# A change to a kernel

A Trainium2 kernel in raw Bass. Each change is traced through the code before it is run; then its result is given, and at the end why.

## The inputs

From the reference program:

~~~python
kernel_name = 'mk_lm_tower_d1_tok_ids256_r4_2f75c2'
~~~

The reference program's inputs, by name, type and shape:

~~~text
x: int32 [2, 1024]
L0_tok_emb_byte: float32 [64, 64]
L0_tok_hash_tables: float32 [4, 1024, 64]
L0_tok_Wq: float32 [64, 64]
L0_tok_bq: float32 [64]
L0_tok_conv_w: float32 [64, 1, 4]
L0_tok_conv_b: float32 [64]
L0_tok_Win: float32 [132, 128]
L0_tok_b_in: float32 [128]
L0_tok_Wg: float32 [128, 32]
L0_tok_bg: float32 [32]
L0_tok_Wi: float32 [128, 32]
L0_tok_bi: float32 [32]
L0_tok_Wo: float32 [32, 128]
L0_tok_bo: float32 [128]
L0_tok_ln_g: float32 [128]
L0_tok_ln_b: float32 [128]
L0_tok_mlp_w: float32 [3, 128, 128]
L0_tok_mlp_b: float32 [3, 128]
L0_tok_Wout: float32 [128, 64]
L0_tok_bout: float32 [64]
L0_attn_ln_gamma: float32 [64]
L0_attn_ln_beta: float32 [64]
L0_attn_Wq: float32 [64, 64]
L0_attn_bq: float32 [64]
L0_attn_Wk: float32 [64, 64]
L0_attn_bk: float32 [64]
L0_attn_Wv: float32 [64, 64]
L0_attn_bv: float32 [64]
L0_attn_Wpos: float32 [64, 64]
L0_attn_bpos: float32 [64]
L0_attn_Wo: float32 [64, 64]
L0_attn_bo: float32 [64]
L0_attn_u_bias: float32 [1, 4, 1, 16]
L0_attn_v_bias: float32 [1, 4, 1, 16]
L0_ffn_Wr: float32 [64, 8]
L0_ffn_br: float32 [8]
L0_ffn_W1: float32 [8, 64, 64]
L0_ffn_b1: float32 [8, 64]
L0_ffn_g1: float32 [8, 64]
L0_ffn_be1: float32 [8, 64]
L0_ffn_m1: float32 [8, 64]
L0_ffn_v1: float32 [8, 64]
L0_ffn_W2: float32 [8, 64, 64]
L0_ffn_b2: float32 [8, 64]
L0_ffn_g2: float32 [8, 64]
L0_ffn_be2: float32 [8, 64]
L0_ffn_m2: float32 [8, 64]
L0_ffn_v2: float32 [8, 64]
L0_ffn_Wo: float32 [8, 64, 64]
L0_ffn_bo: float32 [8, 64]
~~~

## The kernel

This version passes the check below. Parts that the changes do not touch are left out, as marked.

~~~python
from contextlib import ExitStack
import numpy as np
import concourse.bass as bass
from concourse import mybir
F32 = mybir.dt.float32
BF16 = mybir.dt.bfloat16
I32 = mybir.dt.int32
U32 = mybir.dt.uint32
ALU = mybir.AluOpType
ACT = mybir.ActivationFunctionType
AX = mybir.AxisListType
P = 128
B, T = 2, 1024
NT = T // P
NC = 2
CT = T // NC
TC = CT // P
V = 64
E = 64
H = 128
SS = 32
NW = 4
WINDOWS = (2, 4, 8, 16)
OFFSETS = (1, 2, 4, 8)
BASE, MOD = 257, 1024
KC = 4
SCH = 32
NQ = 4
QT = T // NQ
QG = QT // SCH
NL = 3
NH, HD = 4, 16
REL = 30
NR = 2 * REL + 1
HALF = 64
LPAD = HALF + 1
PW = 192
WIN = 192
EDGE = 32
NP6 = 96
NE, NPAIR = 8, 4
EPS_LN, EPS_BN = 1e-5, 1e-3
RING = 12
EXPERT_UNITS = tuple(b * NC + c for c in range(NC) for b in range(B))
LAG = 3
QKG = ((0, 0), (0, 1), (1, 0), (0, 2), (2, 0), (1, 1))
UNITS = B * NC
STEPS = 16
EARLY = 4
LAST = UNITS * NPAIR
NORMS = ((0, 1), (2,), (3,))
PROLOGUE = (
    ("windows", 0, 0), ("hidden", 0, 0), ("windows", 0, 1), ("hidden", 0, 1), ("tail", 0, 0), ("tail", 0, 1),
    ("tail", 0, 2), ("windows", 1, 0), ("tail", 0, 3), ("hidden", 1, 0), ("windows", 1, 1), ("tail", 0, 4), ("tail", 0, 5),
    ("tail", 0, 6), ("hidden", 1, 1), ("tail", 0, 7), ("tail", 0, 8), ("setup", 0, 0), ("setup", 0, 1), ("tail", 1, 0),
    ("setup", 0, 2), ("setup", 0, 3), ("tail", 1, 1), ("setup", 0, 4), ("tail", 1, 2), ("setup", 0, 5), ("tail", 1, 3),
    ("setup", 0, 6), ("tail", 1, 4))
SLOT = STEPS * UNITS
BESIDE = {k: (("tail", 1, 5 + k),) for k in range(4)} | {4 + k: (("setup", 1, k),) for k in range(7)} | {
    SLOT - 3: (("norm", 0, 0),), SLOT - 2: (("norm", 0, 1),), SLOT: (("norm", 0, 2),),
    SLOT + 1: (("route", 0, 1),), SLOT + 2: (("route", 0, 2),), SLOT + 3: (("route", 0, 3),),
    SLOT + 4: (("first", 0),), SLOT + 5: (("relu", 0), ("first", 1))} | {
    SLOT + 6 + 2 * g: (("relu", g + 1), ("second", g), *((("third", g - 1),) if g else ())) for g in range(EARLY)} | {
    SLOT + 7 + 2 * g: (("out", g), ("mix", g), ("first", g + 2)) for g in range(EARLY)} | {
    SLOT + 15: (("norm", 1, 0),), SLOT + 16: (("norm", 1, 1),), SLOT + 18: (("norm", 1, 2),)}
EPILOGUE = (
    ("weigh", 3, 6), ("weigh", 3, 7), ("kept", 3), ("relu", 5), ("second", 4), ("third", 3), ("combine", 0), ("out", 4),
    ("mix", 4), ("finish", 3, 0), ("finish", 3, 1), ("first", 6), ("relu", 6), ("second", 5), ("third", 4), ("out", 5),
    ("mix", 5), ("finish", 3, 2), ("finish", 3, 3), ("first", 7), ("relu", 7), ("finish", 3, 4), ("norm", 2, 0),
    ("second", 6), ("third", 5), ("out", 6), ("mix", 6), ("norm", 2, 1), ("first", 8), ("relu", 8), ("second", 7),
    ("out", 7), ("mix", 7), ("third", 6), ("first", 9), ("relu", 9), ("second", 8), ("third", 7), ("combine", 1),
    ("out", 8), ("norm", 2, 2), ("first", 10), ("relu", 10), ("second", 9), ("out", 9), ("route", 1, 1), ("first", 11),
    ("relu", 11), ("second", 10), ("out", 10), ("route", 1, 2), ("first", 12), ("relu", 12), ("second", 11), ("out", 11),
    ("route", 1, 3), *((what, g) for g in range(8, 12) for what in ("mix", "third")), ("combine", 2),
    *(step for g in range(12, LAST) for step in (
        *((("first", g + 1), ("relu", g + 1)) if g + 1 < LAST else ()), ("second", g), ("out", g), ("mix", g),
        *((("third", g - 1),) if g > 12 else ()))),
    ("third", LAST - 1), ("combine", 3))
FINISH = (4, 5, 6, 8, 9)
def order():
    steps = list(PROLOGUE)
    for t in range(STEPS * (UNITS + 1) + LAG):
        if t < STEPS * UNITS:
            steps.append(("maxima", *divmod(t, STEPS)))
        e = t - STEPS - LAG
        if e >= 0:
            steps.append(("exps", *divmod(e, STEPS)))
            u, k = divmod(e - 4, STEPS)
            if u >= 0 and k % 2 == 0:
                steps.append(("weigh", u, k // 2))
            u, k = divmod(e - STEPS, STEPS)
            if u >= 0 and k == 3:
                steps.append(("kept", u))
            if u >= 0 and k in FINISH:
                steps.append(("finish", u, FINISH.index(k)))
        u = (t + 1 - LAG) // STEPS - 1
        if t == STEPS * (u + 1) + LAG - 1 and 0 <= u < UNITS:
            steps.append(("rows", u))
        steps += BESIDE.get(t, ())
    return (*steps, *EPILOGUE)
def tower_bank(b):
    return 0 if b else 4
def max_bank(u):
    return 0 if u else 4
def f2_bank(g):
    return 2 if g < 12 or g % 2 else 6
def norm_units(i):
    return range(NC) if i < B else NORMS[i - B]
def normed(i):
    return sum(len(norm_units(k)) for k in range(i))
def constants():
    power = [1]
    for _ in range(max(WINDOWS) - 1):
        power.append(power[-1] * BASE % MOD)
    band = np.zeros((P, 2, NW, P), np.float32)
    for k, w in enumerate(WINDOWS):
        for j in range(w):
            for t in range(P):
                src = t - j
                band[src % P, 0 if src >= 0 else 1, k, t] = power[j]
    n = np.arange(NR, dtype=np.float32)[:, None]
    div = np.exp(np.arange(0, E, 2, dtype=np.float32) * np.float32(-np.log(10000.0) / E)).astype(np.float32)
    ang = n * div
    enc = np.stack([np.sin(ang), np.cos(ang)], axis=-1).reshape(NR, E).astype(np.float32)
    heads = (np.arange(E)[:, None] // HD == np.arange(NH)[None, :]).astype(np.float32)
    start = (np.arange(QT) % SCH == 0).astype(np.float32)
    pair = (np.arange(NE)[:, None, None] == 2 * np.arange(NPAIR)[None, :, None] + np.arange(P)[None, None, :] // E)
    return {
        "band": band.reshape(P, -1),
        "ident": np.eye(P, dtype=np.float32),
        "encT": np.ascontiguousarray(enc.T),
        "heads": heads,
        "start": np.broadcast_to(start, (P, QT)).copy(),
        "pair": pair.astype(np.float32).reshape(NE, NPAIR * P),
        "iota": np.arange(P, dtype=np.float32)[:, None],
    }
PACK128 = (("mlp", NL * H), ("wg", SS), ("wi", SS), ("wout", E), ("wo4", H), ("fwo", NPAIR * E), ("start", QT))
PACK64 = (("winh", H), ("aqk", 2 * E), ("av", E), ("wpos", E), ("encT", NR), ("ao", E), ("wr", NE), ("w1", NE * E),
          ("heads", NH))
COLS = (("b_in", 1), ("ln_g", 1), ("ln_b", 1), ("mlp_b", NL), ("bg", 1), ("bi", 1), ("conv_b", 1), ("gamma", 1),
        ("beta", 1), ("bqk", 1), ("u", 1), ("v", 1), ("bpos", 1), ("bo", 1), ("convw", KC // 2), ("f1", 5 * NPAIR), ("f2", 5 * NPAIR))
ROWS = (("bq", E), ("bout", E), ("bv", E), ("ao_b", E), ("br", NE))
def spans(pack):
    at, out = 0, {}
    for name, n in pack:
        out[name] = (at, at + n)
        at += n
    return out, at
S128, N128 = spans(PACK128)
S64, N64 = spans(PACK64)
SCOL, NCOL = spans(COLS)
SROW, NROW = spans(ROWS)
def tower(nc, a):
    with ExitStack() as ctx:
        def sb(name, shape, dt=F32):
            return ctx.enter_context(nc.sbuf_tensor(name, shape, dt))
        made = {}
        def sem(name):
            if name not in made:
                made[name] = ctx.enter_context(nc.semaphore(name))
            return made[name]
        ps = ctx.enter_context(nc.psum_tensor("ps", [P, 8, 512], F32))
        bank = [ps[:, i, :] for i in range(8)]
        w128, w64, cols, rows = sb("w128", [P, N128]), sb("w64", [P, N64]), sb("cols", [P, NCOL]), sb("rows", [P, NROW])
        ident, band = sb("ident", [P, P]), sb("band", [P, 2, NW, P])
        emb3 = sb("emb3", [E, V + H + E])
        iota, pair = sb("iota", [P, 1]), sb("pair", [P, NPAIR, P])
        xi, xf = sb("xi", [B * NT, P], I32), sb("xf", [B * NT, P])
        xcol = sb("xcol", [P, B, NT + 1])
        hi32 = sb("hi32", [P, NW, B * NT], I32)
        idx = sb("idx", [P, NW, B * NT], I32)
        prob = sb("prob", [P, RING, CT])
        probf = prob[:].rearrange("p r t -> p (r t)")
        emb = probf[:, 0:B * NT * NW * E].rearrange("p (n k e) -> p n k e", k=NW, e=E)
        onehot = probf[0:V + NW, B * NT * NW * E:B * NT * NW * E + B * T]
        gtab = sb("gtab", [V + NW, H])
        qtab = sb("qtab", [V, E])
        cdiag = sb("cdiag", [P, KC // 2, E])
        posb = sb("posb", [P, NH, NR])
        prod = sb("prod", [P, TC, NW, E])
        sc, sm = sb("sc", [P, TC, NW]), sb("sm", [P, TC])
        hf = sb("hf", [P, TC, E])
        hfT = sb("hfT", [P, B, KC - 1 + T])
        cf = sb("cf", [E, CT])
        hT = sb("hT", [H, B * T])
        scan = sb("scan", [P, 6, QT])
        th, ga, gd, d0, d1, cum = (scan[:, i, :] for i in range(6))
        nstart = sb("nstart", [P, QT])
        cw, aw = sb("cw", [P, QT]), sb("aw", [P, QT])
        ends = sb("ends", [P, 2, QG])
        endsf = sb("endsf", [SS, NQ, 2, QG])
        carry = sb("carry", [SS, 1 + NQ * QG])
        carryq = sb("carryq", [P, QG])
        bnc, bns = sb("bnc", [P, NC, TC, 6]), sb("bns", [P, NC, TC, 2])
        rs, rt, rv = sb("rs", [P, NT]), sb("rt", [P, NT]), sb("rv", [P, NT])
        xn = sb("xn", [P, NC, TC, H])
        act_s = sb("act_s", [H, NC, CT])
        qsc, qbi, vbi, bgh = sb("qsc", [P, 1]), sb("qbi", [P, 1]), sb("vbi", [E, 1]), sb("bgh", [P, 1])
        htok = sb("htok", [P, B * NT, E])
        prodf = prod[:].rearrange("p n k e -> p (n k e)")
        la, lb = (prodf[:, i * NT * E:(i + 1) * NT * E].rearrange("p (n e) -> p n e", e=E) for i in range(2))
        lc = sb("lc", [P, NT])
        states = band[:].rearrange("p a k t -> p (a k t)")
        lnT = sb("lnT", [P, B * T])[:]
        qk32 = act_s[:].rearrange("p c t -> p (c t)")
        hfTf = hfT[:].rearrange("p b t -> p (b t)")
        qv, wT = hfTf[:, 0:T], hfTf[:, T:2 * T]
        fin = hT[:, 0:B * NT * E].rearrange("p (n e) -> p n e", e=E)
        ctxs, ctxT = hT[:, B * NT * E:B * NT * E + CT], hT[0:E, B * NT * E + CT:B * NT * E + 2 * CT]
        part = [sb(f"part{i}", [P, T], BF16) for i in range(3)]
        qst, kst = sb("qst", [P, B, NH, T], BF16), sb("kst", [P, B, NH, T], BF16)
        vt = sb("vt", [P, B, NT, NH, 32])
        pad = probf.rearrange("p (c n h w) -> p c n h w", c=NC, n=TC, h=NH)
        bias = sb("bias", [P, B, NT, NH, WIN])
        pend = sb("pend", [P, B, NT, NH, 2])
        mx = sb("mx", [P, B, NT, NH, 3])
        junk = sb("junk", [P, 2, WIN], BF16)
        tv = sb("tv", [P, 3, TC, NH])
        tr = sb("tr", [P, 3, TC, NH])
        tp = sb("tp", [P, 3, 3, TC, NH], BF16)
        identb = sb("identb", [P, P], BF16)
        den = sb("den", [P, TC, NH])
        xnf = xn[:].rearrange("p c n h -> p (c n h)")
        ctxn = xnf[:, 0:TC * E].rearrange("p (n e) -> p n e", e=E)
        rw = xnf[:, TC * E:TC * (E + NE)].rearrange("p (n e) -> p n e", e=NE)
        rwf = rw.rearrange("p n e -> p (n e)")
        w2bd = scan[:, 0:2, :].rearrange("p a (b t) -> p (a b) t", t=P)
        fsc, fbi = sb("fsc", [P, 2, NPAIR]), sb("fbi", [P, 2, NPAIR])
        bo8 = sb("bo8", [NE, E])
        rwm = sb("rwm", [P, TC])
        ff = [bias[:, b, 0:TC].rearrange("p n h w -> p (n h w)")[:, k * CT:(k + 1) * CT] for b in range(B)
              for k in range(TC * NH * WIN // CT)]
        f1, f3 = ff[0:2], ff[6:6 + NPAIR]
        f2 = (ff[2], ff[3], act_s[:, 0, :], act_s[:, 1, :])
        wbc = ((ff[4], ff[5], ff[10], ff[11]), [sb(f"wbc1_{p}", [P, CT])[:] for p in range(NPAIR)])
        spare = bias[:, 1].rearrange("p n h w -> p (n h w)").bitcast(I32)
        xrep, xsh = spare[0:V + NW, 0:B * T], spare[0:V + NW, B * T:2 * B * T]
        def c128(name):
            return w128[:, S128[name][0]:S128[name][1]]
        def c64(name, n=E):
            return w64[0:n, S64[name][0]:S64[name][1]]
        def col(name, i=0, n=P):
            return cols[0:n, SCOL[name][0] + i:SCOL[name][0] + i + 1]
        def row(name, *mid):
            r = rows[:, SROW[name][0]:SROW[name][1]]
            for k in mid:
                r = r.rearrange("p (o n) -> p o n", o=1).to_broadcast([P, k, r.shape[-1]])
            return r
        def padding(c, at, to, of):
            rows_ = pad[:, c].rearrange("p n h w -> p (n h) w")
            return rows_[:, :, at:to], rows_[:, :, of:of + 1].to_broadcast([P, TC * NH, to - at])
# ... lines 252 to 255 left out
            def load(name, dst, src):
                sp.dma_start(dst, src).then_inc(sem(name), 16)
# ... lines 258 to 280 left out
                def stack(parts):
                    for i in parts:
                        sp.wait_ge(sem(f"part_out{i}"), 16 * (b + 1))
                        for g, pair_ in enumerate(QKG):
                            for side, st in enumerate((qst, kst)):
                                if pair_[side] == i:
                                    load(f"stacked{b}", st[HD * g:HD * g + HD, b, :, :],
                                         a["parts"][b, i, side].rearrange("h d t -> d h t"))
# ... lines 289 to 312 left out
        def _(pool):
            def after(ins, name, n):
                ins.then_inc(sem(name), 1)
                pool.wait_ge(sem(name), n)
# ... lines 317 to 328 left out
            after(nc.gpsimd.memset(kst[NP6:P, :, :, :], 1.0), "st_set", 1)
            after(nc.gpsimd.memset(vt[:, :, :, :, HD:32], 0.0), "vt_zero", 1)
            after(nc.gpsimd.memset(vt[:, :, :, :, HD:HD + 1], 1.0), "st_set", 2)
            after(nc.gpsimd.memset(mx[:], -3.0e38), "st_set", 3)
            n_corners = 0
# ... lines 334 to 345 left out
        def _(act):
            def af(out, in_, func, done, **kw):
                nc.scalar.activation(out, in_, func, **kw).then_inc(sem(done), 1)
            act.wait_ge(sem("ld_w"), 16 * 4)
            def windows(b, c):
                i = b * NC + c
                act.wait_ge(sem("sc_shift"), i + 1)
                af(sc[:].rearrange("p n k -> p (n k)"), sc[:].rearrange("p n k -> p (n k)"), ACT.Exp, "sc_exp",
                   scale=E ** -0.5)
# ... lines 355 to 392 left out
            def square(i):
                act.wait_ge(sem("centered"), i + 1)
                n = len(norm_units(i)) * TC
                af(lb[:, 0:n].rearrange("p n e -> p (n e)"), la[:, 0:n].rearrange("p n e -> p (n e)"), ACT.Square,
                   "squared")
# ... lines 398 to 428 left out
            def exps(u, j):
                if u == 0 and j == 0:
                    act.wait_ge(sem("corners"), 2 * UNITS)
                    for c in range(NC):
                        act.wait_ge(sem(f"skew_out{c}"), 16 * B)
                for e in (2 * (STEPS * u + j), 2 * (STEPS * u + j) + 1):
                    act.wait_ge(sem("pe_s"), e + 1)
                    if e >= RING:
                        act.wait_ge(sem("pe_pv"), (e - RING) // NH + 1)
                    af(prob[:, e % RING, :], bank[4 + e % 2], ACT.Exp, "exp")
            def rows(u):
                act.wait_ge(sem("pe_rows"), u + 1)
                c, b = divmod(u, B)
                for h in range(NH):
                    af(qst[NP6:NP6 + 9, b, h, c * CT:(c + 1) * CT], bank[6][32 * h:32 * h + 9, :], ACT.Copy, "rows_in")
            def kept(u):
                act.wait_ge(sem("pe_pv"), NT * (u + 1))
                if u:
                    act.wait_ge(sem("pe_ctx"), u)
                af(ctxs, bank[7], ACT.Copy, "ctxs")
            def finish(u, k):
                if k == 2:
                    act.wait_ge(sem("pe_ctxnT"), u + 1)
                    af(ctxT, bank[6][0:E, :], ACT.Copy, "ctxT")
            def norm_step(j, k):
                if k == 0:
                    square(B + j)
                elif k == 2:
                    for m, u in enumerate(NORMS[j]):
                        act.wait_ge(sem("pe_lnT"), normed(B + j) + m + 1)
                        c, b = divmod(u, B)
                        t0 = b * T + c * CT
                        af(lnT[0:E, t0:t0 + CT], bank[6 if j else m][0:E, :], ACT.Copy, "lnT")
            def route(c, k):
                if k == 1:
                    act.wait_ge(sem("rw_shift"), c + 1)
                    af(rwf, rwf, ACT.Exp, "rw_exp")
                elif k == 2:
                    act.wait_ge(sem("pe_wT"), c + 1)
                    af(wT[0:NE, c * CT:(c + 1) * CT], bank[4 * c + 3][0:NE, :], ACT.Copy, "wT")
                elif k == 3:
                    for p in range(NPAIR):
                        act.wait_ge(sem("pe_wbc"), c * NPAIR + p + 1)
                        af(wbc[c][p], bank[4 * c + p % 2], ACT.Copy, "wbc")
            def first_activation(g):
                p = g % NPAIR
                if g == 0:
                    act.wait_ge(sem("fcols"), 1)
                act.wait_ge(sem("pe_f1"), g + 1)
                if g >= 2:
                    act.wait_ge(sem("pe_f2"), g - 1)
                af(f1[g % 2], bank[g % 2], ACT.Relu, "f1", scale=fsc[:, 0, p:p + 1], bias=fbi[:, 0, p:p + 1])
            def second_activation(g):
                p = g % NPAIR
                act.wait_ge(sem("pe_f2"), g + 1)
                if g >= 4:
                    act.wait_ge(sem("f3"), g - 3)
                af(f2[g % 4], bank[f2_bank(g)], ACT.Relu, "f2", scale=fsc[:, 1, p:p + 1], bias=fbi[:, 1, p:p + 1])
            steps = {"windows": windows, "hidden": hidden, "tail": tail, "setup": setup, "exps": exps, "rows": rows,
                     "kept": kept, "finish": finish, "norm": norm_step, "route": route, "relu": first_activation,
                     "out": second_activation}
            for what, *at in order():
# ... lines 491 to 493 left out
        def _(dve):
            n_chain = [0]
            v = nc.vector
            def link(ins):
                n_chain[0] += 1
                ins.then_inc(sem("dve_chain"), 1)
                dve.wait_ge(sem("dve_chain"), n_chain[0])
            def rsqrt(x, n):
                y, t = rs[:, 0:n], rt[:, 0:n]
                link(v.tensor_scalar(t.bitcast(I32), x.bitcast(I32), 1, None, ALU.logical_shift_right))
                link(v.tensor_scalar(y.bitcast(I32), t.bitcast(I32), -1.0, float(0x5F3759DF), ALU.mult, ALU.add))
                for _ in range(3):
                    link(v.scalar_tensor_tensor(t, y, -0.5, y, ALU.mult, ALU.mult))
                    link(v.tensor_tensor(t, t, x, ALU.mult))
                    link(v.scalar_tensor_tensor(y, t, 1.5, y, ALU.add, ALU.mult))
# ... lines 509 to 648 left out
            def views(i):
                m = len(norm_units(i))
                return (m * TC, la[:, 0:m * TC].rearrange("p (b n) e -> p b n e", b=m),
                        lc[:, 0:m * TC].rearrange("p (b n) -> p b n", b=m),
                        lambda x: x[:, 0:m * TC].rearrange("p (b n o) -> p b n o", b=m, o=1).to_broadcast([P, m, TC, E]))
            def center(i, h):
                n, la4, lc2, over = views(i)
                if i:
                    dve.wait_ge(sem("pe_lnT"), normed(i))
                link(v.tensor_reduce(lc2, h, AX.X, ALU.add))
                link(v.tensor_scalar(lc[:, 0:n], lc[:, 0:n], 1.0 / E, None, ALU.mult))
                v.tensor_tensor(la4, h, over(lc), ALU.subtract).then_inc(sem("centered"), 1)
            def scale(i, twice):
                dve.wait_ge(sem("squared"), i + 1)
                dve.wait_ge(sem("centered"), i + 1)
                n, la4, _, over = views(i)
                link(v.tensor_reduce(lc[:, 0:n], lb[:, 0:n], AX.X, ALU.add))
                x = rv[:, 0:n]
                if twice:
                    link(v.tensor_scalar(x, lc[:, 0:n], (1.0 + EPS_LN) / E, EPS_LN + EPS_LN ** 2, ALU.mult, ALU.add))
                else:
                    link(v.tensor_scalar(x, lc[:, 0:n], 1.0 / E, EPS_LN, ALU.mult, ALU.add))
                rsqrt(x, n)
                v.tensor_tensor(la4, la4, over(rs), ALU.mult).then_inc(sem("ln"), 1)
            def setup(b, k):
# ... lines 674 to 678 left out
                elif k == 4:
# ... lines 680 to 689 left out
                    dve.wait_ge(sem("st_set"), 3)
                    v.tensor_tensor(vt[:, b, :, :, 0:HD], bank[tower_bank(b) + 2].rearrange("p (n h d) -> p n h d", n=NT, h=NH),
                                    rows[:, SROW["bv"][0]:SROW["bv"][1]].rearrange("p (o h d) -> p o h d", o=1, h=NH)
                                    .to_broadcast([P, NT, NH, HD]), ALU.add).then_inc(sem("vt"), 1)
                elif k == 5:
                    dve.wait_ge(sem("pe_far"), b + 1)
                    v.tensor_copy(pend[:, b].rearrange("p n h f -> p (n h f)"), bank[tower_bank(b) + 3][:, 0:NT * NH * 2]
                                  ).then_inc(sem("far"), 1)
            def region_max(u, j):
                c, b = divmod(u, B)
                if j == 0:
                    dve.wait_ge(sem(f"biased{b * NC + c}"), 16 * 2)
# ... lines 702 to 721 left out
            def max_rows(u):
                c, b = divmod(u, B)
                ns = slice(c * TC, (c + 1) * TC)
                far, m3 = pend[:, b, ns], mx[:, b, ns]
# ... lines 726 to 739 left out
            def normalize(u):
                dve.wait_ge(sem("pe_ctx"), u + 1)
                t4 = bank[6].rearrange("p (n h d) -> p n h d", n=TC, h=NH)
                link(v.reciprocal(den[:], t4[:, :, :, HD]))
                for n in range(TC):
                    v.tensor_tensor(ctxn[:, n].rearrange("p (h d) -> p h d", h=NH), t4[:, n, :, 0:HD],
                                    den[:, n].rearrange("p (h o) -> p h o", o=1).to_broadcast([P, NH, HD]),
                                    ALU.mult).then_inc(sem("ctxn"), 1)
            def residual(u):
                c, b = divmod(u, B)
                h = htok[:, (b * NC + c) * TC:(b * NC + c + 1) * TC, :]
                link(v.tensor_tensor(h, h, row("ao_b", TC), ALU.add))
                dve.wait_ge(sem("pe_ao"), u + 1)
                v.tensor_tensor(h, h, bank[6][:, 0:TC * E].rearrange("p (n e) -> p n e", n=TC), ALU.add
                                ).then_inc(sem("htok"), 1)
            def finish(u, k):
                if k == 1:
                    normalize(u)
                elif k == 4:
                    residual(u)
            def norm_step(j, k):
                if k == 0:
                    units = NORMS[j]
                    c, b = divmod(units[0], B)
                    dve.wait_ge(sem("htok"), B + units[-1] + 1)
                    h = htok[:].rearrange("p (b m) e -> p b m e", b=B)[:, b:b + len(units), c * TC:(c + 1) * TC, :]
                    center(B + j, h)
                elif k == 1:
                    scale(B + j, False)
            def route(c, k):
                if k == 1:
                    dve.wait_ge(sem("pe_r"), c + 1)
# ... lines 772 to 782 left out
            def combine(e):
                u = EXPERT_UNITS[e]
                dve.wait_ge(sem("pe_f3"), NPAIR * (e + 1))
                v.tensor_tensor(fin[:, u * TC:(u + 1) * TC, :], htok[:, u * TC:(u + 1) * TC, :],
                                bank[3][:, 0:TC * E].rearrange("p (n e) -> p n e", n=TC), ALU.add
                                ).then_inc(sem("fin"), 1)
            def mix(g):
                e, p = divmod(g, NPAIR)
                dve.wait_ge(sem("wbc"), NPAIR * (e // B) + p + 1)
                dve.wait_ge(sem("f2"), g + 1)
                if e:
                    dve.wait_ge(sem("pe_f3"), g - NPAIR + 1)
                v.tensor_tensor(f3[p], f2[g % 4], wbc[e // B][p], ALU.mult).then_inc(sem("f3"), 1)
            steps = {"windows": windows, "tail": tail, "setup": setup, "maxima": region_max, "finish": finish,
                     "norm": norm_step, "route": route, "mix": mix, "combine": combine}
            for what, *at in order():
                if what in steps:
                    steps[what](*at)
        @block.tensor
        def _(pe):
            mm = nc.tensor.matmul
            def tr_(out, in_, n=P):
                return nc.tensor.transpose(out, in_, ident[0:n, 0:n])
            pe.wait_ge(sem("ld_ident"), 16)
            pe.wait_ge(sem("xf"), 1)
            tr_(bank[0][:, 0:B * NT], xf[:], B * NT).then_inc(sem("pe_x"), 1)
            pe.wait_ge(sem("ld_band"), 16)
            pe.wait_ge(sem("xcol"), 1)
            for k in range(NW):
                o = bank[1][:, k * B * NT:(k + 1) * B * NT].rearrange("p (b n) -> p b n", b=B)
                mm(o, band[:, 0, k, :], xcol[:, :, 1:NT + 1], start=True, stop=False)
                last = mm(o, band[:, 1, k, :], xcol[:, :, 0:NT], start=False, stop=True)
            last.then_inc(sem("pe_hash"), 1)
            pe.wait_ge(sem("ld_emb"), 32)
            mm(bank[2][0:V, 0:H + E], emb3[:, 0:V], emb3[:, V:V + H + E], start=True, stop=True)
            pe.wait_ge(sem("ld_w"), 16 * 4)
            mm(bank[2][0:E, 256:256 + NR], c64("wpos"), c64("encT"), start=True, stop=True).then_inc(sem("pe_tab"), 1)
            pe.wait_ge(sem("tab"), 18)
            pe.wait_ge(sem("onehot"), 2)
            def windows(b, c):
                i = b * NC + c
                for q in ((0, 1) if i == 0 else (i + 1,) if i + 1 < B * NC else ()):
                    if q >= 2:
                        pe.wait_ge(sem("sc_shift"), q - 1)
                    for n in range(TC):
                        t0 = (q * TC + n) * P
                        last = mm(bank[q % 2 * 2][:, n * E:(n + 1) * E], onehot[0:V, t0:t0 + P], qtab[:], start=True, stop=True)
                    last.then_inc(sem("pe_q"), 1)
            def hidden(b, c):
                i = b * NC + c
                if i:
                    pe.wait_ge(sem("h0"), i)
                mm(bank[3], gtab[:], onehot[:, i * CT:(i + 1) * CT], start=True, stop=False)
                pe.wait_ge(sem("hf"), i + 1)
                for n in range(TC):
                    for half in range(2):
                        last = mm(bank[1][E * half:E * half + E, n * P:(n + 1) * P], hf[:, n, :], ident[:],
                                  start=True, stop=True)
                last.then_inc(sem("pe_hfT"), 1)
                pe.wait_ge(sem("hfT"), 2 * (i + 1))
                for j in range(KC // 2):
                    last = mm(bank[1][0:E, :], cdiag[:, j, :], hfT[:, b, c * CT + 2 * j:c * CT + 2 * j + CT],
                              start=(j == 0), stop=(j == KC // 2 - 1))
                last.then_inc(sem("pe_conv"), 1)
                pe.wait_ge(sem("cf"), i + 1)
                mm(bank[3], c64("winh"), cf[:], start=False, stop=True).then_inc(sem("pe_h0"), 1)
            def tail(b, k):
                if k == 0:
                    pe.wait_ge(sem("h0"), NC * (b + 1))
                    if b:
                        pe.wait_ge(sem("sc_shift"), NC * B)
                    for o, w in ((0, "wg"), (QT, "wi")):
                        for q in range(NQ):
                            last = mm(bank[tower_bank(b)][SS * q:SS * q + SS, o:o + QT], c128(w),
                                      hT[:, b * T + q * QT:b * T + (q + 1) * QT], start=True, stop=True)
                    last.then_inc(sem("pe_gd"), 1)
                elif k == 1:
                    pe.wait_ge(sem("ends"), b + 1)
                    for q in range(NQ):
                        last = mm(bank[tower_bank(b) + 2][0:SS, q * 2 * QG:(q + 1) * 2 * QG], ident[:, SS * q:SS * q + SS],
                                  ends[:].rearrange("p a g -> p (a g)"), start=True, stop=True)
                    last.then_inc(sem("pe_ends"), 1)
                elif k == 2:
                    pe.wait_ge(sem("carry"), b + 1)
                    for q in range(NQ):
                        last = mm(bank[tower_bank(b) + 2][SS * q:SS * q + SS, 128:128 + QG], ident[0:SS, 0:SS],
                                  carry[:, q * QG:(q + 1) * QG], start=True, stop=True)
                    last.then_inc(sem("pe_carry"), 1)
                elif k == 3:
                    pe.wait_ge(sem("h_bo"), b + 1)
                    pe.wait_ge(sem("states"), NQ * (b + 1))
                    for c in range(NC):
                        for n in range(TC):
                            t0 = c * CT + n * P
                            o = bank[tower_bank(b) + 2 + c][:, n * H:(n + 1) * H]
                            mm(o, hT[:, b * T + t0:b * T + t0 + P], ident[:], start=True, stop=False)
                            last = mm(o, states[:, t0:t0 + P], c128("wo4"), start=False, stop=True)
                        last.then_inc(sem("pe_y"), 1)
                elif k == 4:
                    for c in range(NC):
                        i = b * NC + c
                        pe.wait_ge(sem("xn"), TC * (i + 1))
                        for n in range(TC):
                            last = tr_(bank[tower_bank(b) + c][:, n * P:(n + 1) * P], xn[:, c, n, :])
                        last.then_inc(sem("pe_xnT"), 1)
                elif k < 5 + NL:
                    l = k - 5
                    for c in range(NC):
                        i = b * NC + c
                        if l:
                            pe.wait_ge(sem("mlp_add"), (b * NL + l - 1) * NC + c + 1)
                        else:
                            pe.wait_ge(sem("hn"), i + 1)
                        mm(bank[tower_bank(b) + 2 - 2 * (l % 2) + c], c128("mlp")[:, l * H:(l + 1) * H], hT[:, i * CT:(i + 1) * CT],
                           start=True, stop=True).then_inc(sem("pe_mlp"), 1)
                else:
                    pe.wait_ge(sem("mlp_add"), NL * NC * (b + 1))
                    for n in range(NT):
                        last = mm(bank[tower_bank(b)][:, n * E:(n + 1) * E], hT[:, b * T + n * P:b * T + (n + 1) * P], c128("wout"),
                                  start=True, stop=True)
                    last.then_inc(sem("pe_out"), 1)
            def ln_transposes(i, first):
                pe.wait_ge(sem("ln"), i + 1)
                for m in range(len(norm_units(i))):
                    for n in range(TC):
                        last = tr_(bank[first + m][0:E, n * P:(n + 1) * P], la[:, m * TC + n, :])
                    last.then_inc(sem("pe_lnT"), 1)
            def setup(b, k):
                if k == 2:
                    ln_transposes(b, tower_bank(b) + 2)
                elif k == 3:
                    pe.wait_ge(sem("lnT_zero"), 1)
                    for c in range(NC):
                        i = b * NC + c
                        pe.wait_ge(sem("lnT"), i + 1)
                        mm(bank[tower_bank(b) + c], c64("aqk", P), lnT[:, i * CT:(i + 1) * CT], start=True, stop=True
                           ).then_inc(sem("pe_qk"), 1)
                elif k == 4:
                    for n in range(NT):
                        last = mm(bank[tower_bank(b) + 2][:, n * E:(n + 1) * E], lnT[:, b * T + n * P:b * T + (n + 1) * P],
                                  c64("av", P), start=True, stop=True)
                    last.then_inc(sem("pe_v"), 1)
                elif k >= 5:
                    c = k - 5
                    if not c:
                        pe.wait_ge(sem("qv"), NC * (b + 1))
                        for n in range(NT):
                            last = mm(bank[tower_bank(b) + 3][:, n * 2 * NH:(n + 1) * 2 * NH], qv[:, n * P:(n + 1) * P],
                                      posb[:, :, 0::NR - 1], start=True, stop=True)
                        last.then_inc(sem("pe_far"), 1)
                    for n in range(c * TC, (c + 1) * TC):
                        if n >= 2:
                            pe.wait_ge(sem("padmid"), b * NT + n - 1)
                        mm(bank[tower_bank(b) + n % 2][:, 0:NH * NR], qv[:, n * P:(n + 1) * P],
                           posb[:].rearrange("e h r -> e (h r)"), start=True, stop=True).then_inc(sem("pe_pos"), 1)
            def max_scores(u, j):
                c, b = divmod(u, B)
                h, n = j % NH, c * TC + j // NH
                i = STEPS * u + j
                if c == 0 and j == 0:
                    pe.wait_ge(sem(f"stacked{b}"), 16 * 12)
                    pe.wait_ge(sem("st_set"), 3)
                if u <= 1 and j == 0:
                    pe.wait_ge(sem("vt"), u + 1)
                    pe.wait_ge(sem("far"), u + 1)
                    pe.wait_ge(sem("padmid"), NT * (u + 1))
                if i >= 2:
                    pe.wait_ge(sem("mx"), i - 1)
                for a_ in range(2):
                    last = mm(bank[max_bank(u) + 2 * (i % 2) + a_], qst[0:NP6, b, h, n * P:(n + 1) * P],
                              kst[0:NP6, b, h, a_ * 512:(a_ + 1) * 512], start=True, stop=True)
                last.then_inc(sem("pe_m"), 1)
            def key_scores(u, i):
                c, b = divmod(u, B)
                k, h = divmod(i, NH)
                e = u * NT * NH + i
                if i < NH:
                    pe.wait_ge(sem("rows_in"), NH * u + i + 1)
                if i == 0:
                    pe.wait_ge(sem(f"biased{b * NC + c}"), 16 * 2)
                    pe.wait_ge(sem("corners"), 2 * (b * NC + c + 1))
                if e >= 2:
                    pe.wait_ge(sem("exp"), e - 1)
                o = bank[4 + e % 2]
                t0 = c * CT
                left, right = min(max(k * P, t0), t0 + CT), min(max((k + 1) * P, t0), t0 + CT)
                def product(rows_, s0, s1, q0, q1, at, stop):
                    return mm(o[at:at + s1 - s0, q0 - t0:q1 - t0], kst[0:rows_, b, h, s0:s1], qst[0:rows_, b, h, q0:q1],
                              start=True, stop=stop)
                def position(j0, j1, n, at, q0=0, q1=P):
                    return mm(o[at:at + j1 - j0, n * P + q0 - t0:n * P + q1 - t0], bias[:, b, n, h, j0:j1],
                              ident[:, q0:q1], start=False, stop=True)
                if left > t0:
                    last = product(NP6 + 9, k * P, (k + 1) * P, t0, left, 0, True)
                if right < t0 + CT:
                    last = product(NP6 + 6, k * P, (k + 1) * P, right, t0 + CT, 0, True)
                before, after = t0 <= (k - 1) * P < t0 + CT, t0 <= (k + 1) * P < t0 + CT
                if left < right:
                    product(NP6 + 3, k * P, (k + 1) * P, left, right, 0, False)
                    last = position(EDGE, EDGE + P, k, 0)
                if before:
                    product(NP6 + 3, k * P, k * P + EDGE, k * P - EDGE, k * P, 0, False)
                if after:
                    product(NP6 + 3, (k + 1) * P - EDGE, (k + 1) * P, (k + 1) * P, (k + 1) * P + EDGE, P - EDGE, False)
                if before:
                    last = position(EDGE + P, WIN, k - 1, 0, P - EDGE, P)
                if after:
                    last = position(0, EDGE, k + 1, P - EDGE, 0, EDGE)
                last.then_inc(sem("pe_s"), 1)
            def weigh(u, k):
                b = u % B
                pe.wait_ge(sem("exp"), (u * NT + k + 1) * NH)
                if u and k == 0:
                    pe.wait_ge(sem("ctxs"), u)
                for h in range(NH):
                    last = mm(bank[7][32 * h:32 * h + 32, :], vt[:, b, k, h, :], prob[:, ((u * NT + k) * NH + h) % RING, :],
                              start=(k == 0), stop=(k == NT - 1))
                last.then_inc(sem("pe_pv"), 1)
            def exps(u, j):
                key_scores(u, 2 * j)
                key_scores(u, 2 * j + 1)
            def rows(u):
                if u >= 2:
                    pe.wait_ge(sem("htok"), B + u - 1)
                pe.wait_ge(sem("tp"), u + 1)
                for h in range(NH):
                    for n in range(TC):
                        last = mm(bank[6][32 * h:32 * h + 9, n * P:(n + 1) * P],
                                  tp[:, :, :, n, h].rearrange("p a q -> p (a q)"), identb[:], start=True, stop=True)
                last.then_inc(sem("pe_rows"), 1)
            def finish(u, k):
                if k == 0:
                    pe.wait_ge(sem("ctxs"), u + 1)
                    pe.wait_ge(sem("rows_in"), NH * min(u + 2, UNITS))
                    pe.wait_ge(sem("htok"), B + u)
                    if u == UNITS - 1:
                        pe.wait_ge(sem("lnT"), normed(B + 2))
                    for n in range(TC):
                        last = tr_(bank[6][:, n * P:(n + 1) * P], ctxs[:, n * P:(n + 1) * P])
                    last.then_inc(sem("pe_ctx"), 1)
                elif k == 2:
                    pe.wait_ge(sem("ctxn"), TC * (u + 1))
                    for n in range(TC):
                        last = tr_(bank[6][0:E, n * P:(n + 1) * P], ctxn[:, n, :])
                    last.then_inc(sem("pe_ctxnT"), 1)
                elif k == 3:
                    pe.wait_ge(sem("ctxT"), u + 1)
                    for n in range(TC):
                        last = mm(bank[6][:, n * E:(n + 1) * E], ctxT[:, n * P:(n + 1) * P], c64("ao"),
                                  start=True, stop=True)
                    last.then_inc(sem("pe_ao"), 1)
            def norm_step(j, k):
                if k == 2:
                    if j == 0:
                        pe.wait_ge(sem("mx"), UNITS * STEPS)
                    ln_transposes(B + j, 6 if j else 0)
            def route(c, k):
                if k == 1:
                    pe.wait_ge(sem("lnT"), normed(B + 1 + 2 * c))
                    if c:
                        pe.wait_ge(sem("exp"), UNITS * NT * NH)
                    for n in range(TC):
                        o, t0 = bank[4 * c + 2][:, n * NE:(n + 1) * NE], c * CT + n * P
                        mm(o, lnT[:, t0:t0 + P], c64("wr", P), start=True, stop=False)
                        last = mm(o, lnT[:, T + t0:T + t0 + P], c64("wr", P), start=False, stop=True)
                    last.then_inc(sem("pe_r"), 1)
                elif k == 2:
                    pe.wait_ge(sem("rw"), c + 1)
                    for n in range(TC):
                        last = tr_(bank[4 * c + 3][0:NE, n * P:(n + 1) * P], rw[:, n, :])
                    last.then_inc(sem("pe_wT"), 1)
                elif k == 3:
                    pe.wait_ge(sem("wT"), c + 1)
                    pe.wait_ge(sem("ld_f"), 16 * 4)
                    for p in range(NPAIR):
                        if p >= 2:
                            pe.wait_ge(sem("wbc"), NPAIR * c + p - 1)
                        mm(bank[4 * c + p % 2], pair[:, p, :], wT[:, c * CT:(c + 1) * CT], start=True, stop=True
                           ).then_inc(sem("pe_wbc"), 1)
            def first_layer(g):
                u, p = EXPERT_UNITS[g // NPAIR], g % NPAIR
                if g >= B * NPAIR and not p:
                    pe.wait_ge(sem("lnT"), normed(B + g // NPAIR))
                if g == 0:
                    pe.wait_ge(sem("wbc"), NPAIR)
                if g >= 2:
                    pe.wait_ge(sem("f1"), g - 1)
                mm(bank[g % 2], c64("w1", P)[:, p * P:(p + 1) * P], lnT[:, u * CT:(u + 1) * CT],
                   start=True, stop=True).then_inc(sem("pe_f1"), 1)
            def third_layer(g):
                e, p = divmod(g, NPAIR)
                t0 = EXPERT_UNITS[e] % NC * CT
                pe.wait_ge(sem("f3"), g + 1)
                if e and not p:
                    pe.wait_ge(sem("fin"), e)
                for n in range(TC):
                    o = bank[3][:, n * E:(n + 1) * E]
                    if not p:
                        mm(o, wT[0:NE, t0 + n * P:t0 + (n + 1) * P], bo8[:], start=(n == 0), stop=False)
                    last = mm(o, f3[p][:, n * P:(n + 1) * P], c128("fwo")[:, p * E:(p + 1) * E],
                              start=False, stop=(p == NPAIR - 1 and n == TC - 1))
                last.then_inc(sem("pe_f3"), 1)
            def second_layer(g):
                e, p = divmod(g, NPAIR)
                pe.wait_ge(sem("f1"), g + 1)
                if g:
                    pe.wait_ge(sem("f2"), g)
                mm(bank[f2_bank(g)], w2bd[:, p, :], f1[g % 2], start=True, stop=True).then_inc(sem("pe_f2"), 1)
            steps = {"windows": windows, "hidden": hidden, "tail": tail, "setup": setup, "maxima": max_scores,
                     "exps": exps, "rows": rows, "weigh": weigh, "finish": finish, "norm": norm_step, "route": route,
                     "first": first_layer, "second": second_layer, "third": third_layer}
            for what, *at in order():
                if what in steps:
                    steps[what](*at)
def skewed(skew, b, ns, g):
    flat = skew[b, ns].rearrange("n h p c -> (n h) (p c)")
    at = HALF * g * PW + LPAD - 2
    return flat[:, at:at + HALF * (PW - 1)].rearrange("m (i c) -> i m c", c=PW - 1)[:, :, 0:2 * HALF]
def layout(inputs):
    w = {k: np.asarray(v) for k, v in inputs.items()}
    t = lambda n: w["L0_tok_" + n]
    a = lambda n: w["L0_attn_" + n]
    f = lambda n: w["L0_ffn_" + n]
    k = constants()
    tall = lambda x, n=P: np.concatenate([x, np.zeros((n - x.shape[0], x.shape[1]), np.float32)])
    pairs = lambda x: x.reshape(NPAIR, 2 * E).T
    v1 = lambda x: x.reshape(-1, 1)
    w128 = {
        "mlp": t("mlp_w").transpose(1, 0, 2).reshape(H, NL * H), "wg": t("Wg"), "wi": t("Wi"), "wout": t("Wout"),
        "wo4": np.tile(t("Wo"), (NQ, 1)),
        "fwo": f("Wo").reshape(NPAIR, 2 * E, E).transpose(1, 0, 2).reshape(P, NPAIR * E), "start": k["start"],
    }
    w64 = {
        "winh": t("Win")[E:2 * E], "aqk": np.concatenate([a("Wq").T, a("Wk").T], 1), "av": a("Wv").T,
        "wpos": a("Wpos").T, "encT": k["encT"], "ao": a("Wo").T, "wr": f("Wr"),
        "w1": f("W1").transpose(1, 0, 2).reshape(E, NE * E), "heads": k["heads"],
    }
    cols = {
        "b_in": v1(t("b_in")), "ln_g": v1(t("ln_g")), "ln_b": v1(t("ln_b")), "mlp_b": t("mlp_b").T,
        "bg": np.tile(v1(t("bg")), (NQ, 1)), "bi": np.tile(v1(t("bi")), (NQ, 1)), "conv_b": tall(v1(t("conv_b"))),
        "gamma": tall(v1(a("ln_gamma"))), "beta": tall(v1(a("ln_beta"))),
        "bqk": np.concatenate([v1(a("bq")), v1(a("bk"))]), "u": tall(v1(a("u_bias"))), "v": tall(v1(a("v_bias"))),
        "bpos": tall(v1(a("bpos"))), "bo": v1(t("bo")),
        "convw": t("conv_w")[:, 0, :].reshape(E, KC // 2, 2).transpose(2, 0, 1).reshape(P, KC // 2),
        "f1": np.concatenate([pairs(f(n)) for n in ("b1", "g1", "be1", "m1", "v1")], 1),
        "f2": np.concatenate([pairs(f(n)) for n in ("b2", "g2", "be2", "m2", "v2")], 1),
    }
    rows = {"bq": t("bq"), "bout": t("bout"), "bv": a("bv"), "ao_b": a("bo"), "br": f("br")}
    side = lambda pack, d: np.concatenate([d[n] for n, _ in pack], 1)
    return {
        "x": w["x"], "ident": k["ident"], "band": k["band"], "iota": k["iota"], "pair": tall(k["pair"]),
        "emb3": np.concatenate([t("emb_byte").T, t("Win")[0:E], t("Wq")], 1), "winm": t("Win")[2 * E:],
        "w128": side(PACK128, w128), "w64": tall(side(PACK64, w64)), "cols": side(COLS, cols),
        "rows": np.concatenate([rows[n] for n, _ in ROWS])[None, :], "bo8": f("bo"),
        "w2": f("W2").reshape(NPAIR, 2, E, E).transpose(1, 2, 0, 3), "table": t("hash_tables").reshape(NW * MOD, E),
    }
def kernel(**inputs):
    import concourse.bacc as bacc
    from concourse.bass_utils import run_bass_kernel_spmd
    nc = bacc.Bacc("TRN2", target_bir_lowering=False, num_devices=1)
    arrays = {k: np.ascontiguousarray(v) for k, v in layout(inputs).items()}
    tensors = {k: nc.dram_tensor("in_" + k, v.shape, mybir.dt.from_np(v.dtype), kind="ExternalInput").ap()
               for k, v in arrays.items()}
    tensors["out"] = nc.dram_tensor("result", (B, T, E), F32, kind="ExternalOutput").ap()
    tensors["skew"] = nc.dram_tensor("skewed", (B, NT, NH, P, PW), F32).ap()
    tensors["parts"] = nc.dram_tensor("query_key_parts", (B, 3, 2, NH, HD, T), BF16).ap()
    tower(nc, tensors)
    return run_bass_kernel_spmd(nc, [{"in_" + k: v for k, v in arrays.items()}], core_ids=[0]).results[0]["result"]
~~~

## The check

Each version is built for the chip and then run in the instruction-level simulator with its race detector on. The run must end, and the outputs must be finite and agree with the reference within bounds. A version can fail by a data race, a semaphore race, a deadlock, NaN or inf, wrong values, a read of memory that it has not written, or a refusal by the build. The simulator fills memory that was never written with NaN and refuses most reads of bytes that still belong to an earlier tile. The race detector takes semaphore waits and drains, with what follows from them, as order. Queue order serves between TensorE's matmuls and transposes, except in the row-tile case below; on another engine it does not order a compute instruction's write after an earlier compute instruction's read, whatever the distance. It also counts as data races, when nothing orders them, two engines on one PSUM bank and 32-partition quadrant, reads included; two matmuls from different row tiles of one tiling mode into one bank and quadrant; and two Pool instructions in which different Q7 cores both read or both write the same 16 partitions, the cores being counted from each operand's start partition. A wait on an engine's compute instruction covers its earlier compute instructions. Most reads of SBUF or PSUM bytes last written under another tensor's name are refused, padding included.

## Change 1, to the kernel above

~~~diff
--- before.py
+++ after.py
@@ -58,11 +58,12 @@
 SLOT = STEPS * UNITS
 BESIDE = {k: (("tail", 1, 5 + k),) for k in range(4)} | {4 + k: (("setup", 1, k),) for k in range(7)} | {
     SLOT - 3: (("norm", 0, 0),), SLOT - 2: (("norm", 0, 1),), SLOT: (("norm", 0, 2),),
-    SLOT + 1: (("route", 0, 1),), SLOT + 2: (("route", 0, 2),), SLOT + 3: (("route", 0, 3),),
-    SLOT + 4: (("first", 0),), SLOT + 5: (("relu", 0), ("first", 1))} | {
-    SLOT + 6 + 2 * g: (("relu", g + 1), ("second", g), *((("third", g - 1),) if g else ())) for g in range(EARLY)} | {
-    SLOT + 7 + 2 * g: (("out", g), ("mix", g), ("first", g + 2)) for g in range(EARLY)} | {
-    SLOT + 15: (("norm", 1, 0),), SLOT + 16: (("norm", 1, 1),), SLOT + 18: (("norm", 1, 2),)}
+    SLOT + 2: (("route", 0, 1),), SLOT + 4: (("route", 0, 2),), SLOT + 5: (("route", 0, 3),),
+    SLOT + 6: (("first", 0),), SLOT + 7: (("relu", 0), ("first", 1))} | {
+    SLOT + 8 + 2 * g: (("relu", g + 1), ("second", g), *((("third", g - 1),) if g else ())) for g in range(EARLY)} | {
+    SLOT + 9 + 2 * g: (("out", g), ("mix", g), ("first", g + 2), *(("norm", 1, k) for k in range(2) if g + k == 3))
+    for g in range(EARLY)} | {SLOT + 18: (("norm", 1, 2),)}
+KEYS = ((0, 5, 1, 6, 2, 7, 3, 4), (4, 0, 5, 1, 6, 2, 7, 3))
 EPILOGUE = (
     ("weigh", 3, 6), ("weigh", 3, 7), ("kept", 3), ("relu", 5), ("second", 4), ("third", 3), ("combine", 0), ("out", 4),
     ("mix", 4), ("finish", 3, 0), ("finish", 3, 1), ("first", 6), ("relu", 6), ("second", 5), ("third", 4), ("out", 5),
@@ -954,7 +955,7 @@
                 last.then_inc(sem("pe_m"), 1)
             def key_scores(u, i):
                 c, b = divmod(u, B)
-                k, h = divmod(i, NH)
+                k, h = KEYS[c][i // NH], i % NH
                 e = u * NT * NH + i
                 if i < NH:
                     pe.wait_ge(sem("rows_in"), NH * u + i + 1)
@@ -995,7 +996,7 @@
                 if u and k == 0:
                     pe.wait_ge(sem("ctxs"), u)
                 for h in range(NH):
-                    last = mm(bank[7][32 * h:32 * h + 32, :], vt[:, b, k, h, :], prob[:, ((u * NT + k) * NH + h) % RING, :],
+                    last = mm(bank[7][32 * h:32 * h + 32, :], vt[:, b, KEYS[u // B][k], h, :], prob[:, ((u * NT + k) * NH + h) % RING, :],
                               start=(k == 0), stop=(k == NT - 1))
                 last.then_inc(sem("pe_pv"), 1)
             def exps(u, j):
~~~

### Trace

Step 1. The diff, hunk by hunk.
- Schedule table: the `("route", 0, k)` steps move from SLOT+1, +2, +3 to SLOT+2, +4, +5. `first`/`relu` of 0 and `first` 1 move to SLOT+6 and SLOT+7, and the EARLY loops move by two to SLOT+8+2g and SLOT+9+2g. `("norm", 1, 0)` and `("norm", 1, 1)` leave their own entries (SLOT+15, SLOT+16) and come from a generator inside the odd entries. `("norm", 1, 2)` stays at SLOT+18. Banks 0 to 3 and the semaphores `centered`, `squared`, `ln`, `pe_lnT`, `lnT`, `f1`, `f2`, `f3`, `wbc` are concerned.
- `KEYS` is added, a key-block order for each query chunk.
- `key_scores`: `k` comes from `KEYS[c][i // NH]`. Touches `kst`, `qst`, `bias`, banks 4 and 5.
- `weigh`: the `vt` block is indexed by `KEYS[u // B][k]`. Touches `vt`, `prob`, bank 7.

Step 2. The key permutation. Both rows of `KEYS` hold each of 0..7 once: (0,5,1,6,2,7,3,4) and (4,0,5,1,6,2,7,3). In `key_scores`, c = u // 2, the same row that `weigh` picks with `u // B`. For u=0, i=4..7, the key block is 5 and e=4..7, so the probabilities go to `prob` slots 4..7. `weigh(0, 1)` reads slots (0+1)*4+h = 4..7 with `vt[:, 0, 5, h, :]`. For u=2, i=0..3, the key block is 4 and e=64..67, slots 4..7; `weigh(2, 0)` reads (16)*4+h = 64..67 mod 12 = 4..7 with vt block 4. For u=3, i=28..31, the block is 3, e=124..127, slots 4..7; `weigh(3, 7)` takes block 3 and the same slots. The pairing is consistent. The flags `start=(k == 0)` and `stop=(k == NT - 1)` still count positions, so the sum begins and ends properly.

Step 3. Does an out-of-order key block lose a wait? The line `if i < NH: pe.wait_ge(sem("rows_in"), NH * u + i + 1)` uses i=h in the first four trips, whichever block comes first, so each head's rows are in before use. All key columns are covered by `stacked{b}` at 16*12, waited on before the c=0 maxima. All vt blocks of b come with the single `vt` increment, waited on with `u <= 1 and j == 0` in `max_scores`, earlier on the PE queue. The wait on `biased` and `corners` stands at i == 0, before any position product.

Step 4. Which bias blocks are read? For c=0 and block 4, left=right=512, `before` is 0 <= 384 < 512, so block n=3 is read. For c=1 and block 3, t0=512, left=right=512, `after` is 512 <= 512, so n=4. Every bias read is still in chunk c. For c=0 block 5, left = 512 > 0 gives one product over columns 0..511 and nothing else. Bank start flags inside a block keep their order. The expert buffers in `bias[:, b, 0:TC]` are written only from SLOT+5 on; the last chunk-0 score has exps index 31, at t=50. The `pe_wbc` increments that ACT waits on come later on PE, so those reads are covered.

Step 5. Expand the new schedule entries. SLOT=64, EARLY=4.
- g=0: 72 has relu 1, second 0; 73 has out 0, mix 0, first 2.
- g=1: 74 has relu 2, second 1, third 0; 75 has out 1, mix 1, first 3.
- g=2: 76, then 77 has out 2, mix 2, first 4, and the generator.
- g=3: 78, then 79 has out 3, mix 3, first 5, and the generator.
The generator is `("norm", 1, k) for k in range(2) if g + k == 3`. At g=0 no k fits (k=3 is out of range). At g=1, k would be 2, also out of range. At g=2, k=1 fits, giving `("norm", 1, 1)` at t=77. At g=3, k=0 fits, giving `("norm", 1, 0)` at t=79. No key collides with another: 72..79 and 82 are distinct, so no later entry overrides these two.

Step 6. Is that order harmful? In the earlier table the centring step came at 79 and the scaling step at 80. Now the scaling step is first. ScalarE, VectorE and TensorE walk the same `order()`. On VectorE, `norm_step(1, 1)` calls `scale(B + j, False)` = `scale(3, False)`. Its first lines are `dve.wait_ge(sem("squared"), i + 1)` and `dve.wait_ge(sem("centered"), i + 1)`, both for the value 4.

Step 7. Who can bring `centered` to 4? Each `center` call increments it once, at its closing `.then_inc(sem("centered"), 1)`. Calls 0 and 1 belong to `setup` of the two batches (their body is partly left out, but the waits `i + 1` fix the numbering), call 2 is `norm_step(0, 0)` at t=61, and call 3 is `norm_step(1, 0)`, now at t=79. At t=77 the count is 3. The next increment stands behind the waiting instruction on the same VectorE queue. Can `squared` reach 4 otherwise? ACT's `square(3)` stands in `norm_step(1, 0)` at t=79 and begins with `act.wait_ge(sem("centered"), i + 1)`, again 4. Both therefore hang on the VectorE instruction that follows the wait.

Step 8. Does some other engine let VectorE go? The semaphores `centered` and `squared` have no other printed producer. VectorE stops at t=77, after `mix(2)`. ACT goes on to `square(3)` at 79 and stops; PE then starves, at the latest in `ln_transposes(3, 6)`, which waits for `ln` 4.

Step 9. Is there an earlier stop or fault in the moved steps? `norm(0, 2)` at 64 precedes `route(0, 1)` at 66, whose PE wait is for `lnT` 6 = normed(3). Route steps 66, 68, 69 keep their order, `first(0)` at 70 waits for `wbc` 4, and `first(1)` at 71 comes before `relu(1)` at 72. `third(0)` at 74 waits for `f3` 1, from `mix(0)` at 73. `residual(2)` falls at t=19+16+32+9=76. These chains run through. Banks 0 to 3 are free of maxima after t=63, by `pe.wait_ge(sem("mx"), UNITS * STEPS)`. The moved steps keep their relative sequence and their waits, so no conflict is seen before the stop.

Step 10. Weighing. The key permutation is sound in the printed lines. The generator reverses the two norm steps for the second normalization group: scaling waits for centring that is queued behind it on the same engine. This happens on every schedule and before any output leaves. The left-out lines of `setup` could matter only if they incremented `centered` once more, which would contradict the `i + 1` numbering. The forecast is a deadlock at VectorE's wait for `squared` >= 4.

Verdict before the run: it deadlocks (chance of passing: 2 in 100).

### Result

The version deadlocked.

~~~text
DeadlockException: Deadlock detected!
simulate(): machine quiescent with 41 timeline(s) still parked — deadlock:
  core 0 I-144: parked on SemWait { wait: SyncWait { sync_type: semaphore, id: 124, ant_name: Some("fin"), wait_mode: sem_ge_imm, wait_value: Some(1), wait_reg: None }, receive_overhead_ns: 0 }
  core 0 I-2106: parked on SemWait { wait: SyncWait { sync_type: semaphore, id: 155, ant_name: Some("squared"), wait_mode: sem_ge_imm, wait_value: Some(4), wait_reg: None }, receive_overhead_ns: 11 }
  core 0 I-3780: parked on SemWait { wait: SyncWait { sync_type: semaphore, id: 166, ant_name: Some("exp"), wait_mode: sem_ge_imm, wait_value: Some(123), wait_reg: None }, receive_overhead_ns: 29 }
[cut]
~~~

## Trying a fix

Steps 5 to 7 found it: the generator puts `("norm", 1, 1)` at 77, so VectorE parks on `squared` >= 4. `exp` >= 123 is PE at e=124, t=81, after ACT's 122 exps; `fin` >= 1 follows. The list is cut. Centring must come first.

~~~diff
--- before.py
+++ after.py
@@ -62,5 +62,5 @@
     SLOT + 6: (("first", 0),), SLOT + 7: (("relu", 0), ("first", 1))} | {
     SLOT + 8 + 2 * g: (("relu", g + 1), ("second", g), *((("third", g - 1),) if g else ())) for g in range(EARLY)} | {
-    SLOT + 9 + 2 * g: (("out", g), ("mix", g), ("first", g + 2), *(("norm", 1, k) for k in range(2) if g + k == 3))
+    SLOT + 9 + 2 * g: (("out", g), ("mix", g), ("first", g + 2), *(("norm", 1, k) for k in range(2) if g - k == 2))
     for g in range(EARLY)} | {SLOT + 18: (("norm", 1, 2),)}
 KEYS = ((0, 5, 1, 6, 2, 7, 3, 4), (4, 0, 5, 1, 6, 2, 7, 3))
~~~

With g - k == 2, centring falls at t=77 and scaling at t=79, ahead of the transposes at 82. The centring wait for `htok` 5 is met by `residual(2)` at 76, earlier on VectorE, and ACT's `square(3)` then follows at 77. `mix(2)` needs only `out(2)`, queued before the square on ACT. The moved route steps and the key order keep their waits; the remaining risk is a hidden fault in left-out route or softmax lines. Chance of passing: 91 in 100.

The patched version passed the check.

The run confirms that the cycle is gone and shows no second fault, though the patched version was not run on a chip. The patch cures the order and gives up nothing of the change. No other printed place has the slip. `mix(2)` does not need "only" `out(2)`: it waits for `sem("wbc")` too, met from t=69. The wait for `fin` >= 1 at I-144 stands in left-out lines; the printed producer of `fin`, `combine(0)`, is queued behind VectorE's stop.

## Why change 1 failed

The deciding rule is in the code: ScalarE, VectorE and TensorE each walk `order()`, and a wait cannot be met by an instruction behind it on its own queue. Before the change, separate entries at `SLOT + 15` and `SLOT + 16` kept centring ahead of scaling. The Trainium skill's PSUM page calls the VectorE queue strict FIFO, so a chip would hang too (not run).

The trace in hindsight. The forecast was right. Steps 5 to 7 decided it. The message also shows where PE stops: in the t=81 scores, inside step 8's bound "at the latest in `ln_transposes(3, 6)`". The numbering of the first two `center` calls in step 7 rested on partly left-out `setup` lines; the result supports it. The patched version keeps `KEYS` and passes, so the conclusion of steps 2 to 4 on the key order stands for the simulator.

To carry over. When a comprehension with a condition such as `g + k == 3` spreads the steps of one chain over a shared schedule, expand it value by value and check that the step that produces comes before the step that waits on the same in-order engine.
